# A change to a kernel

A Trainium2 kernel in raw Bass. Each change is traced through the code before it is run; then its result is given, and at the end why.

## The inputs

The reference program's inputs, by name, type and shape:

~~~text
L0_attn_hidden_states: float32 [8, 256, 256]
L0_attn_Wq: float32 [2048, 256]
L0_attn_Wk: float32 [2048, 256]
L0_attn_Wv: float32 [2048, 256]
L0_attn_Wg: float32 [2048, 256]
L0_attn_Wo: float32 [256, 2048]
L0_attn_Ws1: float32 [16, 256]
L0_attn_Ws2: float32 [1024, 16]
L0_attn_bs2: float32 [1024]
L0_attn_g_norm_weight: float32 [128]
L0_ffn_gate_W_packed: int32 [2048, 128]
L0_ffn_gate_scales: float32 [2048, 8]
L0_ffn_up_W_packed: int32 [2048, 128]
L0_ffn_up_scales: float32 [2048, 8]
L0_ffn_down_W_packed: int32 [256, 1024]
L0_ffn_down_scales: float32 [256, 64]
~~~

## The kernel

This version passes the check below. Parts that the changes do not touch are left out, as marked.

~~~python
from contextlib import ExitStack
import numpy as np
import concourse.bass as bass
from concourse import mybir
F32 = mybir.dt.float32
F32R = mybir.dt.float32r
F16 = mybir.dt.float16
I32 = mybir.dt.int32
ALU = mybir.AluOpType
ACT = mybir.ActivationFunctionType
AX_X = mybir.AxisListType.X
P = 128
B, T, D = 8, 256, 256
H, DK, DV, M = 16, 128, 128, 64
# ... lines 15 to 17 left out
BP = B // 2
TOK = 2 * T
KT = D // P
NT = TOK // P
# ... lines 22 to 26 left out
STEPS = HP * BP
# ... lines 28 to 32 left out
def build(nc, x, w_qkvg, w_packed, w_scaled, w_slot, w_slot1, g_norm, rope_tab, out):
    with ExitStack() as ctx:
# ... lines 35 to 38 left out
        acc = sb("acc", [P, BP * NT, D])
        xh = sb("xh", [P, KT, B * T], F32R)
        xl = sb("xl", [P, KT, B * T], F32R)
        wqk = [sb(f"wqk_{s}", [P, KT, 512], F32R) for s in ("hi", "lo")]
        wvg = [sb(f"wvg_{s}", [P, KT, 512], F32R) for s in ("hi", "lo")]
        wgu = [sb(f"wgu_{s}", [P, KT, 512], F32R) for s in ("hi", "lo")]
        wod = [sb(f"wod_{s}", [P, 4, D], F32R) for s in ("hi", "lo")]
        raw = sb("raw", [P, KT * 1024])
# ... lines 47 to 51 left out
        h1 = sb("h1", [SLOT_K, BP, TOK], F32R)
# ... lines 53 to 56 left out
        ident = sb("ident", [P, P])
        esT = [sb(f"esT{i}", [P, TOK]) for i in range(2)]
        enzT = [sb(f"enzT{i}", [P, TOK]) for i in range(2)]
        esJ = sb("esJ", [P, NT, P])
# ... lines 61 to 64 left out
        vS = [sb(f"vS{i}", [P, NT, 256]) for i in range(2)]
        G = [sb(f"G{i}", [P, NT * 256]) for i in range(2)]
# ... lines 67 to 72 left out
        og = sb("og", [P, NT * 256])
# ... lines 74 to 87 left out
        bns = sb("bns", [P, NT, 6])
        mv = sb("mv", [P, NT, 2])
        bank = [ctx.enter_context(nc.psum_tensor(f"bank{i}", [P, 512], F32)) for i in range(8)]
        pj = bank[0:4]
        sc = bank[4:6]
        rg = bank[6:8]
        x_in = [sem(f"x_in{i}") for i in range(BP)]
# ... lines 95 to 99 left out
        vg_full, qk_full, ffn_full = sem("vg_full"), sem("qk_full"), sem("ffn_full")
        xT_full, h1_full = sem("xT_full"), sem("h1_full")
        ws2_hi = sem("ws2_hi")
        scales_set, out_w, gn_half = sem("scales_set"), sem("out_w"), sem("gn_half")
        A_off, W_off, v_ready, gtanh, p_ready, osq_done = (
            sem("A_off"), sem("W_off"), sem("v_ready"), sem("gtanh"), sem("p_ready"), sem("osq_done"))
        ogT_hi, ff_sq, ff_tanh, inter_hi = sem("ogT_hi"), sem("ff_sq"), sem("ff_tanh"), sem("inter_hi")
        swapped, es_ready, J_ready, w_hi = sem("swapped"), sem("es_ready"), sem("J_ready"), sem("w_hi")
        xh_done, h1_done, ws1_hi = sem("xh_done"), sem("h1_done"), sem("ws1_hi")
        A_diag, W_diag, G_ready, okz_done, mx_done = (
            sem("A_diag"), sem("W_diag"), sem("G_ready"), sem("okz_done"), sem("mx_done"))
        ssum_done, rs_done, rs2_done, ms_done, msn_done, mse_done, scal_done = (
            sem("ssum_done"), sem("rs_done"), sem("rs2_done"), sem("ms_done"), sem("msn_done"),
            sem("mse_done"), sem("scal_done"))
        og_done, ogT_lo, acc_done, qe_ready = sem("og_done"), sem("ogT_lo"), sem("acc_done"), sem("qe_ready")
        ff_arg, ff_gelu, inter_done = sem("ff_arg"), sem("ff_gelu"), sem("inter_done")
        cos_done, sin_done, clip_done, scan_done, enz_ready = (
            sem("cos_done"), sem("sin_done"), sem("clip_done"), sem("scan_done"), sem("enz_ready"))
        code_step = sem("code_step")
        ws2_lo, h1_lo = sem("ws2_lo"), sem("h1_lo")
        bn_done, mv_done, var_done, xn_done, xl_done = (
            sem("bn_done"), sem("mv_done"), sem("var_done"), sem("xn_done"), sem("xl_done"))
        mlp_w, down_w = sem("mlp_w"), sem("down_w")
        roped, sub_done, inter_lo, pow_done, w_lo = (
            sem("roped"), sem("sub_done"), sem("inter_lo"), sem("pow_done"), sem("w_lo"))
        const_set, consts, ws1_lo, xpow_done = sem("const_set"), sem("consts"), sem("ws1_lo"), sem("xpow_done")
        x_rows = x.rearrange("b (n p) d -> p (b n) d", p=P)
        out_rows = out.rearrange("b (n p) d -> p (b n) d", p=P)
# ... lines 128 to 134 stand in the diff
        def wait(eng, s, value):
            if not isinstance(value, int) or value > 0:
                eng.wait_ge(s, value)
        def tokens(bp, tile=None):
            return slice(bp * TOK, (bp + 1) * TOK) if tile is None else slice(
                bp * TOK + tile * P, bp * TOK + (tile + 1) * P)
        def sc_bank(bp, kind, i=0):
            return sc[(SC_STEP * bp + SC_SLOTS[kind][i]) % 2]
        def each_stage(eng, stage):
            for bp in range(BP):
                stage(0, bp, bp == 0, False)
            with eng.Fori(1, HP - 1) as hp:
                for bp in range(BP):
                    stage(hp, bp, False, False)
            for bp in range(BP):
                stage(HP - 1, bp, False, bp == BP - 1)
        def three(pe, dst, stat, mov, start, stop):
            pe.matmul(dst, stat[0], mov[0], start=start, stop=False)
# ... lines 153 to 156 left out
        def _(sp):
            for bp in range(BP):
                sp.dma_start(acc[:, bp * NT:(bp + 1) * NT, :],
                             x_rows[:, bp * NT:(bp + 1) * NT, :]).then_inc(x_in[bp], 16)
# ... lines 161 to 176 left out
            for bp in range(BP):
                sp.wait_ge(acc_done, 2 * ((HP - 1) * BP + bp + 1))
                sp.dma_start(out_rows[:, bp * NT:(bp + 1) * NT, :],
                             acc[:, bp * NT:(bp + 1) * NT, :]).then_inc(out_sent, 16)
            sp.wait_ge(out_sent, 16 * BP)
        @block.tensor
        def _(pe):
            def project_vg(n, bp, hp, i, free):
# ... lines 185 to 188 left out
                for k in range(KT):
                    mm = three(pe, pj[i][:, :], [a[:, k, tokens(bp, i)] for a in xhl],
                               [w[:, k, :] for w in wvg], k == 0, k == KT - 1)
                mm.then_inc(vg_full, 1)
            def project_qk(n, bp, hp, i):
                if i == 0:
                    wait(pe, w_lo, 4 * hp + W_QK + 1)
                pe.wait_ge(G_ready, 4 * n + i + 1)
                for k in range(KT):
                    mm = three(pe, pj[i][:, :], [w[:, k, i * P:(i + 1) * P] for w in wqk],
                               [a[:, k, tokens(bp)] for a in xhl], k == 0, k == KT - 1)
                mm.then_inc(qk_full, 1)
            def mlp_up(st, bp, hp, i):
# ... lines 202 to 205 left out
                for k in range(KT):
                    mm = three(pe, pj[i][:, :], [w[:, k, col:col + P] for w in wgu],
                               [a[:, k, tokens(bp)] for a in xhl], k == 0, k == KT - 1)
                mm.then_inc(ffn_full, 1)
            def slot_scores(n, bp, hp):
                if bp == 0:
                    pe.wait_ge(ws2_lo, 4 * hp + 4)
                pe.matmul(sc_bank((bp - 1) % BP, "S")[:, :] if n is not None else sc[1][:, :],
                          ws2[:, :], h1[:, bp, :], start=True, stop=True).then_inc(S_full, 1)
            def slot_transpose(dst, src):
                for i in range(NT):
                    mm = pe.transpose(dst[:, i * P:(i + 1) * P], src[:, i * P:(i + 1) * P], ident[:, :])
                mm.then_inc(E_full, 1)
# ... lines 219 to 228 left out
            def slot_reads(st):
                pe.wait_ge(A_off, 4 * st + 4)
                pe.wait_ge(J_ready, 2 * st + 1)
                for b in range(2):
                    for h in range(2):
                        a = At[2 * h + b]
                        c = b * 256 + h * M
                        pe.matmul(rg[0][:, c:c + M], a[:, 0, :], esJ[:, 2 * b, h * M:(h + 1) * M],
                                  start=True, stop=True)
                        c += P
                        pe.matmul(rg[0][:, c:c + M], a[:, 1, :], esJ[:, 2 * b, h * M:(h + 1) * M],
                                  start=True, stop=False)
                        mm = pe.matmul(rg[0][:, c:c + M], a[:, 2, :], esJ[:, 2 * b + 1, h * M:(h + 1) * M],
                                       start=False, stop=True)
                mm.then_inc(ok_full, 1)
# ... lines 244 to 251 left out
            def values(st, bp, b):
                for h in range(2):
                    pe.wait_ge(W_off, 4 * st + 2 * h + b + 1)
                    w = Wt[2 * h + b]
                    v0 = vS[bp % 2][:, 2 * b, h * DV:(h + 1) * DV]
                    v1 = vS[bp % 2][:, 2 * b + 1, h * DV:(h + 1) * DV]
                    c = h * DV
                    pe.matmul(rg[b][:, c:c + DV], w[:, 0, :], v0, start=True, stop=True)
                    c += 256
                    pe.matmul(rg[b][:, c:c + DV], w[:, 1, :], v0, start=True, stop=False)
                    mm = pe.matmul(rg[b][:, c:c + DV], w[:, 2, :], v1, start=False, stop=True)
                mm.then_inc(o_full, 1)
            def gated_transpose(done):
                pe.wait_ge(og_done, 2 * done)
                for h in range(2):
                    for i in range(NT):
                        mm = pe.transpose(rg[h][:, i * P:(i + 1) * P],
                                          og[:, i * 256 + h * DV:i * 256 + (h + 1) * DV], ident[:, :])
                    mm.then_inc(ogT_full, 1)
            def outputs(done, b, hp, free_okz):
                if b == 0:
                    pe.wait_ge(ogT_hi, 2 * done)
                    pe.wait_ge(ogT_lo, 2 * done)
                    pe.wait_ge(inter_lo, 2 * done)
                    wait(pe, w_lo, 4 * hp + W_OD + 1)
                elif free_okz is not None:
                    pe.wait_ge(okz_done, free_okz)
                for tt in range(2):
                    cols = slice((2 * b + tt) * P, (2 * b + tt + 1) * P)
                    for s in range(4):
                        src = ogT if s < 2 else inter
                        mm = three(pe, rg[1 - b][:, tt * D:(tt + 1) * D],
                                   [src[u][s % 2][:, cols] for u in range(2)],
                                   [w[:, s, :] for w in wod], s == 0, s == 3)
                mm.then_inc(out_full, 1)
# ... lines 287 to 297 stand in the diff
                pe.wait_ge(xh_done, KT * (bp + 1))
                for k in range(KT):
                    mm = three(pe, dst[:, :], [w[:, k, :] for w in ws1_s],
                               [a[:, k, tokens(bp)] for a in xhl], k == 0, k == KT - 1)
                mm.then_inc(h1_full, 1)
            pe.wait_ge(consts, 1)
            transpose_x(0)
# ... lines 305 to 339 stand in the diff
                mlp_up(st, bp, hp, 0)
                mlp_up(st, bp, hp, 1)
# ... lines 342 to 347 stand in the diff
                    pe.wait_ge(A_off, 4 * st + 3)
                    slot_scores(st, nbp, nhp)
                if not first:
# ... lines 351 to 360 stand in the diff
                slot_reads(st)
                if not first:
                    outputs(st, 0, php, None)
                if not last:
                    project_vg(st + 1, nbp, nhp, 2, True)
                if not first:
                    outputs(st, 1, php, st + 1)
# ... lines 368 to 380 stand in the diff
                        pe.wait_ge(qe_ready, st + 1)
                        pe.wait_ge(A_off, 4 * st + 4)
                    elif i > 1:
                        pe.wait_ge(W_off, 4 * st + i - 1)
                    elif not last:
                        pe.wait_ge(clip_done, st + 2)
# ... lines 387 to 393 stand in the diff
                if not last:
                    pe.wait_ge(es_ready, st + 2)
                    slot_transpose(sc_bank(bp, "E", 0), esT[nbp % 2])
# ... lines 397 to 402 stand in the diff
            outputs(STEPS, 0, HP - 1, None)
            outputs(STEPS, 1, HP - 1, None)
        @block.scalar
        def _(act):
            def split_hi(hp, which):
                if which == W_VG:
                    wait(act, vg_full, 16 * hp)
                    act.wait_ge(raw_in, 16 * hp + 16)
                    dst, src = wvg[0][:, :, :], raw_k[:, :, 512:1024]
                elif which == W_QK:
                    wait(act, qk_full, 16 * hp)
                    act.wait_ge(raw_in, 16 * hp + 16)
                    dst, src = wqk[0][:, :, :], raw_k[:, :, 0:512]
                elif which == W_GU:
                    wait(act, ffn_full, 16 * hp)
                    act.wait_ge(mlp_w, 2 * hp + 2)
                    dst, src = wgu[0][:, :, :], mlp_raw
                else:
                    wait(act, out_full, 8 * hp)
                    act.wait_ge(out_w, hp + 1)
                    act.wait_ge(down_w, 2 * hp + 2)
                    dst, src = wod[0][:, :, :].rearrange("p s c -> p (s c)"), od_raw
                act.activation(dst, src, ACT.Copy).then_inc(w_hi, 1)
            def prepare_scales(hp):
# ... lines 427 to 432 stand in the diff
                wait(act, S_full, BP * hp)
                act.wait_ge(ws2_in, 16 * hp + 16)
                act.activation(ws2[:, :], ws2_raw[:, :], ACT.Copy).then_inc(ws2_hi, 1)
            def copy_v(n, par, i):
                act.wait_ge(vg_full, 4 * n + i + 1)
                if i == 0:
                    wait(act, o_full, 2 * (n - 1))
                act.activation(vS[par][:, i, :], pj[i][:, 0:256], ACT.Copy).then_inc(v_ready, 1)
                wait(act, G_ready, 4 * n + i - 1)
                act.activation(th[i % 2][:, :], pj[i][:, 256:512], ACT.Tanh, scale=0.5).then_inc(gtanh, 1)
            def swap_halves(n, i):
                act.wait_ge(qk_full, 4 * n + i + 1)
                wait(act, roped, 4 * n + i - 1)
                act.activation(xs[i % 2][0:64, :], pj[i][64:128, :], ACT.Copy)
                act.activation(xs[i % 2][64:128, :], pj[i][0:64, :], ACT.Copy).then_inc(swapped, 1)
            def slot_exp(n, par):
                act.wait_ge(clip_done, n + 1)
                act.activation(esT[par][:, :], esT[par][:, :], ACT.Exp).then_inc(es_ready, 1)
            def copy_J(n, which, src):
                act.wait_ge(E_full, 2 * n + which + 1)
                if which == 0:
                    wait(act, ok_full, n)
                    act.activation(esJ[:, :, :].rearrange("p n m -> p (n m)"), src, ACT.Copy).then_inc(J_ready, 1)
                else:
                    wait(act, okz_done, n)
                    act.activation(enzJ[:, :], src, ACT.Copy).then_inc(J_ready, 1)
# ... lines 459 to 462 left out
            def square_o(st, b):
                act.wait_ge(o_full, 2 * st + b + 1)
                wait(act, ms_done, 2 * st + b)
                act.activation(osq[:, :], rg[b][:, :], ACT.Square).then_inc(osq_done, 1)
            def gated_hi(done, h):
                act.wait_ge(ogT_full, 2 * (done - 1) + h + 1)
                wait(act, out_full, 2 * (done - 1))
                act.activation(ogT[0][h][:, :], rg[h][:, :], ACT.Copy).then_inc(ogT_hi, 1)
# ... lines 471 to 481 left out
                act.activation(inter[0][e][:, :], ffb[e][:, :], ACT.Copy).then_inc(inter_hi, 1)
            def x_hi(bp):
                for k in range(KT):
                    act.wait_ge(xT_full, KT * bp + k + 1)
                    act.activation(xh[:, k, tokens(bp)], rg[k][:, :], ACT.Copy).then_inc(xh_done, 1)
            def inner_copy(bp, src):
                act.wait_ge(h1_full, bp + 1)
                for g in range(2):
                    rows = slice(g * GROUP, g * GROUP + RANK)
                    act.activation(h1[rows, bp, :], src[rows, :], ACT.Copy).then_inc(h1_done, 1)
            act.wait_ge(ws1_in, 16)
            for k in range(KT):
                ins = act.activation(ws1_s[0][:, k, :], ws1[:, k, :], ACT.Copy)
            ins.then_inc(ws1_hi, 1)
            act.wait_ge(const_set, 4)
            split_hi(0, W_VG)
            x_hi(0)
# ... lines 499 to 522 stand in the diff
                a_args = (A_diag, A_off, At, bp, "A", st)
                w_args = (W_diag, W_off, Wt, bp, "W", st)
                more = not (isinstance(hp, int) and hp == HP - 1)
                off_diagonal(*a_args, 0, SCALE)
                off_diagonal(*a_args, 1, SCALE)
                gate_square(st, 0)
                gate_tanh(st, 0)
                if bp == 1:
                    split_hi(hp, W_OD)
                if bp == 3 and more:
# ... lines 533 to 538 stand in the diff
                    slot_exp(st + 1, npar)
                if not first:
                    gated_hi(st, 0)
# ... lines 542 to 551 stand in the diff
                    copy_v(st + 1, npar, 2)
                    copy_v(st + 1, npar, 3)
                hidden_hi(st, 0)
                hidden_hi(st, 1)
                if not last:
# ... lines 557 to 562 stand in the diff
                    if i == 1 and bp == 3 and more:
# ... lines 564 to 569 stand in the diff
                    copy_J(st + 1, 1, sc_bank(bp, "E", 1)[:, :])
                square_o(st, 1)
            each_stage(act, stage)
            gated_hi(STEPS, 0)
            gated_hi(STEPS, 1)
        @block.vector
        def _(dve):
            cos = rope[:, 0, :].unsqueeze(1).to_broadcast([P, 2, T])
            sin = rope[:, 1, :].unsqueeze(1).to_broadcast([P, 2, T])
            def two(ap):
                return ap.rearrange("p (b t) -> p b t", b=2)
            def diagonal(full, done, dst, bp, kind, st, i, mask, used):
                dve.wait_ge(full, 4 * st + i + 1)
                wait(dve, *used)
                src = sc_bank(bp, kind, i)[:, 0:3 * P].rearrange("p (n t) -> p n t", n=3)
                dve.tensor_tensor(dst[i][:, 0:3:2, :], src[:, 0:3:2, :], mask[:, :, :], ALU.mult).then_inc(done, 1)
            def sum_squares(st, b):
                dve.wait_ge(osq_done, 2 * st + b + 1)
# ... lines 588 to 604 left out
            def gate_o(par, b):
                for q in range(4):
                    c = slice((4 * b + q) * P, (4 * b + q + 1) * P)
                    ins = dve.scalar_tensor_tensor(
                        out=og[:, c], in0=rg[b][:, q * P:(q + 1) * P], scalar=scal[:, 4 * b + q:4 * b + q + 1],
                        in1=G[par][:, c], op0=ALU.mult, op1=ALU.mult)
                ins.then_inc(og_done, 1)
            def gated_lo(done, h):
                dve.wait_ge(ogT_hi, 2 * (done - 1) + h + 1)
                wait(dve, out_full, 2 * (done - 1))
                dve.tensor_tensor(ogT[1][h][:, :], rg[h][:, :], ogT[0][h][:, :].bitcast(F32),
                                  ALU.subtract).then_inc(ogT_lo, 1)
            def clip(n, par, src):
# ... lines 618 to 620 left out
                dve.tensor_scalar(esT[par][:, :], src, CLAMP, -CLAMP, ALU.min, ALU.max).then_inc(clip_done, 1)
            def gate_g(n, par, i):
                dve.wait_ge(gtanh, 4 * n + i + 1)
                if i == 0:
                    wait(dve, og_done, 2 * (n - 1))
                dve.scalar_tensor_tensor(out=G[par][:, i * 256:(i + 1) * 256], in0=th[i % 2][:, :], scalar=1.0,
                                         in1=pj[i][:, 256:512], op0=ALU.add, op1=ALU.mult).then_inc(G_ready, 1)
            def cumulate(n, par):
                dve.wait_ge(es_ready, n + 1)
                wait(dve, E_full, 2 * (n - 1))
                wait(dve, qe_ready, n - 1)
                for b in range(2):
                    c = slice(b * T, (b + 1) * T)
                    dve.tensor_tensor_scan(enzT[par][:, c], esT[par][:, c], esT[par][:, c], 0.0,
                                           ALU.add, ALU.max).then_inc(scan_done, 1)
            def invert(n, par, b):
                dve.wait_ge(scan_done, 2 * n + b + 1)
                c = slice(b * T, (b + 1) * T)
                dve.reciprocal(enzT[par][:, c], enzT[par][:, c]).then_inc(enz_ready, 1)
            def softmax_in(st):
                dve.wait_ge(ok_full, st + 1)
                dve.wait_ge(J_ready, 2 * st + 2)
                wait(dve, pT_full, st)
                wait(dve, ssum_done, st)
                dve.tensor_tensor(sm[:, :], rg[0][:, :], enzJ[:, :], ALU.mult).then_inc(okz_done, 1)
                dve.wait_ge(okz_done, st + 1)
# ... lines 647 to 660 left out
            def add_share(done, bp, b):
                dve.wait_ge(out_full, 2 * (done - 1) + b + 1)
                wait(dve, acc_done, 2 * (done - 1) + b)
                a = acc[:, bp * NT + 2 * b:bp * NT + 2 * b + 2, :].rearrange("p n c -> p (n c)")
                dve.tensor_tensor(a, rg[1 - b][:, :], a, ALU.add).then_inc(acc_done, 1)
# ... lines 666 to 678 left out
            def slot_query(st, par):
                dve.wait_ge(pT_full, st + 1)
                wait(dve, W_full, 4 * st)
                dve.tensor_tensor(qe[:, :], rg[1][:, :], enzT[par][:, :], ALU.mult).then_inc(qe_ready, 1)
# ... lines 683 to 688 left out
            def decode(hp, part):
                if part == 0:
                    dve.wait_ge(packed_in, 16 * hp + 16)
                    ins = dve.tensor_scalar(packed[:, :], packed[:, :], 0xFF, None, ALU.bitwise_and)
                else:
                    dve.wait_ge(code_step, 5 * hp + part)
                if part == 1:
                    ins = dve.scalar_tensor_tensor(out=codes[:, :], in0=packed[:, :], scalar=12, in1=packed[:, :],
                                                   op0=ALU.logical_shift_left, op1=ALU.bitwise_or)
                if part == 2:
                    ins = dve.tensor_scalar(packed[:, :], codes[:, :], 9, 0x0E000E00, ALU.logical_shift_left,
                                            ALU.bitwise_and)
                if part == 3:
                    ins = dve.tensor_scalar(codes[:, :], codes[:, :], 12, -0x7FFF8000, ALU.logical_shift_left,
                                            ALU.bitwise_and)
                if part == 4:
                    ins = dve.tensor_tensor(packed[:, :], packed[:, :], codes[:, :], ALU.bitwise_or)
                ins.then_inc(code_step, 1)
            def normalise(bp):
                dve.wait_ge(x_in[bp], 16)
                wait(dve, mv_done, NT * bp)
                wait(dve, xn_done, bp)
                for i in range(NT):
                    dve.bn_stats(bns[:, i, :], acc[:, bp * NT + i, :]).then_inc(bn_done, 1)
                for i in range(NT):
                    dve.wait_ge(bn_done, bp * NT + i + 1)
                    if i == 0 and bp:
                        dve.wait_ge(xpow_done, bp)
                    dve.bn_aggr(mv[:, i, :], bns[:, i, :]).then_inc(mv_done, 1)
# ... lines 718 to 727 stand in the diff
                for k in range(KT):
                    dve.wait_ge(xh_done, KT * bp + k + 1)
                    dve.tensor_tensor(xl[:, k, tokens(bp)], rg[k][:, :], xh[:, k, tokens(bp)].bitcast(F32),
                                      ALU.subtract).then_inc(xl_done, 1)
            def slot_lo(hp):
                rows = slice(GROUP, 2 * GROUP)
                dve.wait_ge(ws2_hi, hp + 1)
                dve.tensor_tensor(ws2[rows, :], ws2_raw[rows, :], ws2[rows, :].bitcast(F32),
                                   ALU.subtract).then_inc(ws2_lo, 4)
            def inner_lo(bp, src):
                dve.wait_ge(h1_done, 2 * bp + 2)
                dve.tensor_tensor(h1[2 * GROUP:2 * GROUP + RANK, bp, :], src[0:RANK, :],
                                  h1[0:RANK, bp, :].bitcast(F32), ALU.subtract).then_inc(h1_lo, 1)
            normalise(0)
            x_lo(0)
# ... lines 743 to 768 stand in the diff
                more = not (isinstance(hp, int) and hp == HP - 1)
                a_args = (A_full, A_diag, At, bp, "A", st)
                w_args = (W_full, W_diag, Wt, bp, "W", st)
                if bp == 3 and more:
                    slot_lo(hp + 1)
                diagonal(*a_args, 0, mask_a, (ok_full, st))
# ... lines 775 to 783 stand in the diff
                diagonal(*a_args, 2, mask_a, (ok_full, st))
                if not first:
                    gate_o(npar, 1)
# ... lines 787 to 792 stand in the diff
                if not first:
                    gated_lo(st, 0)
                gate_gelu(st, 1)
# ... lines 796 to 806 stand in the diff
                    add_share(st, pbp, 0)
                if bp == 2 and more:
                    decode(hp + 1, 2)
                if bp == 3 and more:
                    decode(hp + 1, 4)
                if not last:
                    invert(st + 1, npar, 1)
                    gate_g(st + 1, npar, 2)
                softmax_sum(st)
                softmax_inverse(st)
                if not first:
                    add_share(st, pbp, 1)
                if not last:
                    gate_g(st + 1, npar, 3)
                slot_query(st, par)
                if bp == 1 and more:
                    decode(hp + 1, 0)
                if not last:
# ... lines 825 to 834 stand in the diff
                if bp == 2 and more:
                    decode(hp + 1, 3)
            each_stage(dve, stage)
            sum_squares(STEPS - 1, 1)
            norm_arg(STEPS)
            gate_scale(STEPS)
            gate_o((BP - 1) % 2, 0)
            gate_o((BP - 1) % 2, 1)
            gated_lo(STEPS, 0)
            gated_lo(STEPS, 1)
            add_share(STEPS, BP - 1, 0)
            add_share(STEPS, BP - 1, 1)
        @block.gpsimd
        def _(pool):
            def split_lo(hp, which):
                pool.wait_ge(w_hi, 4 * hp + which + 1)
                if which == W_VG:
                    dst, src, hi = wvg[1][:, :, :], raw_k[:, :, 512:1024], wvg[0][:, :, :]
# ... lines 853 to 860 left out
            def dequantise(hp, which):
# ... lines 862 to 864 left out
                if which == W_GU:
                    pool.wait_ge(w_lo, 4 * hp + W_QK + 1)
                    for k in range(KT):
# ... lines 868 to 873 left out
            def rotate(n, i):
                pool.wait_ge(cos_done, 4 * n + i + 1)
                pool.wait_ge(sin_done, 4 * n + i + 1)
                wait(pool, A_full, 4 * n)
                pool.tensor_tensor(qkT[:, i, :], ra[i % 2][:, :], xs[i % 2][:, :], ALU.add).then_inc(roped, 1)
# ... lines 879 to 892 left out
            pool.memset(ident[:, :], 0.0)
            pool.memset(mask_a[:, :, :], SCALE).then_inc(const_set, 1)
            pool.memset(mask_w[:, :, :], 1.0).then_inc(const_set, 1)
            pool.memset(h1[0:2 * GROUP, :, :].bitcast(F32), 1.0).then_inc(const_set, 1)
            pool.wait_ge(const_set, 3)
            pool.memset(h1[2 * GROUP:, :, :].bitcast(F32), 0.0).then_inc(const_set, 1)
            pool.wait_ge(const_set, 4)
            pool.affine_select(out=ident[:, :], in_=ident[:, :], compare_op=ALU.not_equal, fill=1.0, base=0,
                               pattern=[[-1, P]], channel_multiplier=1)
            for m in (mask_a, mask_w):
                ins = pool.affine_select(out=m[:, :, :], in_=m[:, :, :], compare_op=ALU.is_ge, fill=0.0, base=0,
                                         pattern=[[0, 2], [1, P]], channel_multiplier=-1)
            ins.then_inc(consts, 1)
            def x_pow(bp):
                pool.wait_ge(var_done, bp + 1)
                if bp:
                    pool.wait_ge(xn_done, bp)
                pool.tensor_tensor(rstd[:, 0:NT], mse[:, 0:NT], mhalf[:, 0:NT], ALU.pow).then_inc(xpow_done, 1)
            x_pow(0)
            pool.wait_ge(ws1_hi, 1)
            pool.tensor_tensor(ws1_s[1], ws1, ws1_s[0].bitcast(F32), ALU.subtract).then_inc(ws1_lo, 1)
# ... lines 914 to 929 stand in the diff
                    split_lo(hp, W_OD)
                if bp == 3 and more:
# ... lines 932 to 937 stand in the diff
                hidden_lo(st, 1)
                if not last:
                    for i in range(4):
                        rotate(st + 1, i)
                        if i == 1 and bp == 3 and more:
                            split_lo(hp + 1, W_GU)
            each_stage(pool, stage)
            norm_pow(STEPS)
def lay_out(a):
    c = np.ascontiguousarray
    def heads(w):
        return w.reshape(HP, 2, P, P, KT).transpose(0, 3, 4, 1, 2)
    q, k, v, g = (heads(a[f"L0_attn_{n}"]) for n in ("Wq", "Wk", "Wv", "Wg"))
    qk = np.stack([q, k], axis=4).reshape(HP, P, KT, 512)
    vg = np.stack([v, g], axis=3).reshape(HP, P, KT, 512)
    qkvg = np.concatenate([qk, vg], axis=3).reshape(HP, P, KT * 1024)
    def units(w):
        return w.reshape(HP, P, 2, w.shape[1]).transpose(0, 3, 2, 1).reshape(HP, w.shape[1], 2 * P)
# ... lines 956 to 963 left out
    slot1 = np.zeros((P, KT, P), a["L0_attn_Ws1"].dtype)
    for g in range(0, SLOT_K, GROUP):
        slot[:, g:g + RANK] = a["L0_attn_Ws2"].reshape(HP, P, RANK).transpose(0, 2, 1)
        slot[:, g + RANK] = a["L0_attn_bs2"].reshape(HP, P)
        slot1[:, :, g:g + RANK] = a["L0_attn_Ws1"].reshape(RANK, P, KT).transpose(1, 2, 0)
# ... lines 969 to 988 left out
~~~

## The check

Each version is built for the chip and then run in the instruction-level simulator with its race detector on. The run must end, and the outputs must be finite and agree with the reference within bounds. A version can fail by a data race, a semaphore race, a deadlock, NaN or inf, wrong values, a read of memory that it has not written, or a refusal by the build. The simulator fills memory that was never written with NaN and refuses most reads of bytes that still belong to an earlier tile.

## Change 1, to the kernel above

~~~diff
--- before.py
+++ after.py
@@ -128,7 +128,8 @@
         raw_k = raw[:, :].rearrange("p (k n) -> p k n", k=KT)
         mlp_raw = raw[:, 0:1024].rearrange("p (k n) -> p k n", k=KT)
         od_raw = raw[:, 1024:2048]
-        xn = og[:, :].rearrange("p (n d) -> p n d", n=NT)
+        xn = [og[:, :].rearrange("p (n d) -> p n d", n=NT), G[1][:, :].rearrange("p (n d) -> p n d", n=NT),
+              vS[1][:, :, :], og[:, :].rearrange("p (n d) -> p n d", n=NT)]
         ws1 = osq[:, 0:KT * P].rearrange("p (k n) -> p k n", k=KT)
         ws1_s = [ogT[s][0][:, 0:KT * P].rearrange("p (k n) -> p k n", k=KT) for s in range(2)]
         xhl = (xh, xl)
@@ -287,11 +288,20 @@
             def transpose_x(bp):
                 pe.wait_ge(xn_done, bp + 1)
                 for k in range(KT):
-                    if bp:
-                        pe.wait_ge(xh_done, KT * (bp - 1) + k + 1)
-                        pe.wait_ge(xl_done, KT * (bp - 1) + k + 1)
+                    if bp == 1:
+                        pe.wait_ge(xh_done, k + 1)
+                        pe.wait_ge(xl_done, k + 1)
+                    if bp == 2 and k == 0:
+                        pe.wait_ge(h1_done, 4)
+                        pe.wait_ge(h1_lo, 2)
+                    if bp == 2 and k == 1:
+                        pe.wait_ge(J_ready, 2)
+                    if bp == 3 and k == 0:
+                        pe.wait_ge(okz_done, 1)
+                    if bp == 3 and k == 1:
+                        pe.wait_ge(qe_ready, 1)
                     for i in range(NT):
-                        mm = pe.transpose(rg[k][:, i * P:(i + 1) * P], xn[:, i, k::KT], ident[:, :])
+                        mm = pe.transpose(rg[k][:, i * P:(i + 1) * P], xn[bp][:, i, k::KT], ident[:, :])
                     mm.then_inc(xT_full, 1)
             def slot_inner(bp, dst):
                 pe.wait_ge(xl_done, KT * (bp + 1))
@@ -305,35 +315,27 @@
             pe.wait_ge(ws1_lo, 1)
             slot_inner(0, sc[0])
             for i in range(NT):
+                if i == 3:
+                    pe.wait_ge(h1_lo, 1)
+                    pe.wait_ge(h1_done, 2)
+                    slot_scores(None, 0, 0)
                 project_vg(0, 0, 0, i, False)
-            pe.wait_ge(h1_lo, 1)
-            pe.wait_ge(h1_done, 2)
-            slot_scores(None, 0, 0)
             transpose_x(1)
+            project_qk(0, 0, 0, 0)
+            project_qk(0, 0, 0, 1)
             pe.wait_ge(es_ready, 1)
             slot_transpose(sc[0], esT[0])
-            pe.wait_ge(enz_ready, 2)
-            slot_transpose(sc[1], enzT[0])
-            pe.wait_ge(J_ready, 1)
-            slot_inner(1, sc[0])
-            for i in range(4):
-                project_qk(0, 0, 0, i)
-            transpose_x(2)
-            pe.wait_ge(J_ready, 2)
-            slot_inner(2, sc[1])
-            transpose_x(3)
-            pe.wait_ge(h1_done, 4)
-            pe.wait_ge(h1_lo, 2)
-            slot_inner(3, sc[0])
+            project_qk(0, 0, 0, 2)
+            slot_inner(1, rg[0])
+            project_qk(0, 0, 0, 3)
             def stage(hp, bp, first, last):
                 st = 4 * hp + bp
                 nbp = (bp + 1) % BP
                 nhp = hp + 1 if bp == BP - 1 else hp
                 php = hp - 1 if bp == 0 else hp
                 for i in (0, 1):
-                    if first:
-                        pe.wait_ge(h1_done, 2 * (BP - i))
-                        pe.wait_ge(h1_lo, BP - i)
+                    if first and i == 1:
+                        pe.wait_ge(clip_done, 1)
                     else:
                         pe.wait_ge(J_ready, 2 * st + i + 1)
                     scores(st, bp, i, hp)
@@ -342,6 +344,9 @@
                 for i in (2, 3):
                     pe.wait_ge(A_off, 4 * st + i - 1)
                     scores(st, bp, i, hp)
+                if first:
+                    pe.wait_ge(enz_ready, 2)
+                    slot_transpose(rg[1], enzT[0])
                 mlp_up(st, bp, hp, 2)
                 mlp_up(st, bp, hp, 3)
                 if not last:
@@ -351,10 +356,12 @@
                     gated_transpose(st)
                 if not last:
                     project_vg(st + 1, nbp, nhp, 0, True)
+                if first:
+                    transpose_x(2)
+                if not last:
                     project_vg(st + 1, nbp, nhp, 1, True)
                 if first:
-                    pe.wait_ge(xl_done, KT * BP)
-                    pe.wait_ge(xh_done, KT * BP)
+                    slot_inner(2, rg[1])
                 else:
                     pe.wait_ge(ogT_hi, 2 * st - 1)
                     pe.wait_ge(ogT_lo, 2 * st - 1)
@@ -368,13 +375,19 @@
                 if not last:
                     project_vg(st + 1, nbp, nhp, 3, True)
                 pe.wait_ge(p_ready, st + 1)
-                wait(pe, acc_done, 2 * st - 1)
+                if first:
+                    pe.wait_ge(h1_done, 6)
+                    pe.wait_ge(h1_lo, 3)
+                else:
+                    pe.wait_ge(acc_done, 2 * st - 1)
                 for i in range(NT):
                     mm = pe.transpose(rg[1][:, i * P:(i + 1) * P], sm[:, i * P:(i + 1) * P], ident[:, :])
                 mm.then_inc(pT_full, 1)
                 if not last:
                     project_qk(st + 1, nbp, nhp, 0)
                 for i in range(4):
+                    if first and i == 2:
+                        transpose_x(3)
                     if not last and i != 1:
                         project_qk(st + 1, nbp, nhp, max(i, 1))
                     if i == 0:
@@ -387,7 +400,7 @@
                     slot_weights(st, bp, i)
                 pe.wait_ge(v_ready, 4 * st + 4)
                 if first:
-                    pe.wait_ge(okz_done, 1)
+                    slot_inner(3, rg[1])
                 else:
                     pe.wait_ge(acc_done, 2 * st)
                 values(st, bp, 0)
@@ -397,6 +410,9 @@
                     pe.wait_ge(W_off, 4 * st + 4)
                     pe.wait_ge(enz_ready, 2 * (st + 2))
                     slot_transpose(sc_bank(bp, "E", 1), enzT[nbp % 2])
+                if first:
+                    pe.wait_ge(h1_done, 8)
+                    pe.wait_ge(h1_lo, 4)
                 values(st, bp, 1)
             each_stage(pe, stage)
             gated_transpose(STEPS)
@@ -427,6 +443,7 @@
                 act.wait_ge(scaled_in, 16 * hp + 16)
                 act.activation(scaled[:, 0:512], scaled[:, 0:512], ACT.Copy, scale=2.0 ** 14)
                 act.activation(scaled[:, 512:768], scaled[:, 512:768], ACT.Copy, scale=2.0 ** 13).then_inc(scales_set, 1)
+            def prepare_out(hp):
                 act.wait_ge(w_lo, 4 * hp + W_QK + 1)
                 act.activation(od_raw[:, 0:512], scaled[:, 768:1280], ACT.Copy, scale=gn[:, 0:1]).then_inc(out_w, 1)
             def split_slot(hp):
@@ -499,24 +516,24 @@
             split_slot(0)
             inner_copy(0, sc[0])
             split_hi(0, W_QK)
-            for i in range(NT):
-                copy_v(0, 0, i)
+            prepare_scales(0)
+            copy_v(0, 0, 0)
+            copy_v(0, 0, 1)
+            copy_v(0, 0, 2)
             slot_exp(0, 0)
-            x_hi(1)
-            copy_J(0, 0, sc[0][:, :])
-            copy_J(0, 1, sc[1][:, :])
-            inner_copy(1, sc[0])
-            for i in range(4):
-                swap_halves(0, i)
-            x_hi(2)
-            inner_copy(2, sc[1])
-            x_hi(3)
-            inner_copy(3, sc[0])
+            copy_v(0, 0, 3)
             act.wait_ge(const_in, 32)
             act.activation(gn[:, :], gn[:, :], ACT.Copy, scale=0.5).then_inc(gn_half, 1)
             act.wait_ge(gn_half, 1)
-            prepare_scales(0)
+            prepare_out(0)
+            x_hi(1)
+            swap_halves(0, 0)
+            swap_halves(0, 1)
+            copy_J(0, 0, sc[0][:, :])
             split_hi(0, W_GU)
+            swap_halves(0, 2)
+            inner_copy(1, rg[0])
+            swap_halves(0, 3)
             def stage(hp, bp, first, last):
                 st = 4 * hp + bp
                 npar = (bp + 1) % 2
@@ -533,6 +550,8 @@
                     split_hi(hp + 1, W_VG)
                 off_diagonal(*a_args, 2, SCALE)
                 off_diagonal(*a_args, 3, SCALE)
+                if first:
+                    copy_J(0, 1, rg[1][:, :])
                 gate_square(st, 1)
                 gate_tanh(st, 1)
                 if not last:
@@ -542,10 +561,16 @@
                     gated_hi(st, 1)
                 if not last:
                     copy_v(st + 1, npar, 0)
+                if first:
+                    x_hi(2)
+                if not last:
                     copy_v(st + 1, npar, 1)
+                if first:
+                    inner_copy(2, rg[1])
                 if bp == 3 and more:
                     split_hi(hp + 1, W_QK)
                     prepare_scales(hp + 1)
+                    prepare_out(hp + 1)
                 act.wait_ge(sub_done, st + 1)
                 act.activation(sm[:, :], sm[:, :], ACT.Exp).then_inc(p_ready, 1)
                 if not last:
@@ -557,6 +582,8 @@
                     swap_halves(st + 1, 0)
                     swap_halves(st + 1, 1)
                 for i in range(4):
+                    if first and i == 2:
+                        x_hi(3)
                     if not last and i > 1:
                         swap_halves(st + 1, i)
                     off_diagonal(*w_args, i, 1.0)
@@ -564,6 +591,8 @@
                         split_hi(hp + 1, W_GU)
                     if i == 1 and bp == 2 and more:
                         split_slot(hp + 1)
+                if first:
+                    inner_copy(3, rg[1])
                 square_o(st, 0)
                 if not last:
                     copy_J(st + 1, 0, sc_bank(bp, "E", 0)[:, :])
@@ -718,10 +747,8 @@
                 dve.wait_ge(mv_done, (bp + 1) * NT)
                 dve.tensor_scalar(mse[:, 0:NT], mv[:, :, 1], EPS, None, ALU.add).then_inc(var_done, 1)
                 dve.wait_ge(xpow_done, bp + 1)
-                if bp:
-                    dve.wait_ge(xT_full, KT * bp)
                 for i in range(NT):
-                    ins = dve.tensor_scalar(xn[:, i, :], acc[:, bp * NT + i, :], mv[:, i, 0:1],
+                    ins = dve.tensor_scalar(xn[bp][:, i, :], acc[:, bp * NT + i, :], mv[:, i, 0:1],
                                             rstd[:, i:i + 1], ALU.subtract, ALU.mult)
                 ins.then_inc(xn_done, 1)
             def x_lo(bp):
@@ -743,26 +770,24 @@
             normalise(1)
             slot_lo(0)
             inner_lo(0, sc[0])
-            for i in range(NT):
-                gate_g(0, 0, i)
+            gate_g(0, 0, 0)
+            decode(0, 0)
+            gate_g(0, 0, 1)
+            decode(0, 1)
+            gate_g(0, 0, 2)
             clip(0, 0, sc[1][:, :])
+            decode(0, 2)
+            gate_g(0, 0, 3)
+            decode(0, 3)
+            decode(0, 4)
             x_lo(1)
             cumulate(0, 0)
-            invert(0, 0, 0)
-            invert(0, 0, 1)
-            inner_lo(1, sc[0])
             dve.wait_ge(const_in, 32)
             for i in range(4):
                 rope_cos(0, i)
                 rope_sin(0, i)
-            normalise(2)
-            x_lo(2)
-            inner_lo(2, sc[1])
-            normalise(3)
-            for part in range(5):
-                decode(0, part)
-            x_lo(3)
-            inner_lo(3, sc[0])
+                if i == 2:
+                    inner_lo(1, rg[0])
             def stage(hp, bp, first, last):
                 st = 4 * hp + bp
                 par, npar, pbp = bp % 2, (bp + 1) % 2, (bp - 1) % BP
@@ -775,9 +800,13 @@
                 if not first:
                     sum_squares(st - 1, 1)
                 diagonal(*a_args, 1, mask_a, (ok_full, st))
-                if not first:
+                if first:
+                    invert(0, 0, 0)
+                else:
                     norm_arg(st)
                 gate_arg(st, 0)
+                if first:
+                    invert(0, 0, 1)
                 if not first:
                     gate_scale(st)
                     gate_o(npar, 0)
@@ -787,6 +816,8 @@
                 gate_gelu(st, 0)
                 diagonal(*a_args, 3, mask_a, (ok_full, st))
                 hidden(st, 0)
+                if first:
+                    normalise(2)
                 gate_arg(st, 1)
                 if not last:
                     clip(st + 1, npar, sc_bank(bp, "S")[:, :])
@@ -796,11 +827,17 @@
                 if not first:
                     gated_lo(st, 1)
                 hidden(st, 1)
+                if first:
+                    x_lo(2)
                 if not last:
                     gate_g(st + 1, npar, 0)
                     cumulate(st + 1, npar)
                     gate_g(st + 1, npar, 1)
+                if first:
+                    inner_lo(2, rg[1])
                 softmax_in(st)
+                if first:
+                    normalise(3)
                 if not last:
                     invert(st + 1, npar, 0)
                 if not first:
@@ -825,10 +862,14 @@
                     rope_cos(st + 1, 0)
                     rope_sin(st + 1, 0)
                 for i in range(4):
+                    if first and i == 2:
+                        x_lo(3)
                     diagonal(*w_args, i, mask_w, (o_full, 2 * st))
                     if not last and i:
                         rope_cos(st + 1, i)
                         rope_sin(st + 1, i)
+                if first:
+                    inner_lo(3, rg[1])
                 sum_squares(st, 0)
                 if bp == 1 and more:
                     decode(hp + 1, 1)
@@ -914,16 +955,18 @@
             split_lo(0, W_VG)
             x_pow(1)
             split_lo(0, W_QK)
-            for i in range(4):
-                rotate(0, i)
-            x_pow(2)
-            x_pow(3)
             dequantise(0, W_GU)
+            rotate(0, 0)
+            rotate(0, 1)
             split_lo(0, W_GU)
+            rotate(0, 2)
+            rotate(0, 3)
             def stage(hp, bp, first, last):
                 st = 4 * hp + bp
                 more = not (isinstance(hp, int) and hp == HP - 1)
-                if not first:
+                if first:
+                    x_pow(2)
+                else:
                     norm_pow(st)
                 if bp == 1:
                     dequantise(hp, W_OD)
@@ -932,6 +975,8 @@
                     split_lo(hp + 1, W_VG)
                     split_lo(hp + 1, W_QK)
                 subtract_max(st)
+                if first:
+                    x_pow(3)
                 if bp == 3 and more:
                     dequantise(hp + 1, W_GU)
                 hidden_lo(st, 0)
~~~

### Trace

1. The diff, hunk by hunk.
- `xn` becomes a list: og, G[1], vS[1], og for bp 0..3.
- `transpose_x`: waits are per bp (xh/xl_done; h1_done/h1_lo; J_ready; okz_done; qe_ready); it reads `xn[bp]` into rg[k].
- PE prologue: `slot_scores` moves before `project_vg` i=3; `slot_inner(1, rg[0])`; bp 2, 3 and the enzT transpose leave; the first-stage score waits change.
- PE first stage: `slot_transpose(rg[1], enzT[0])`, `transpose_x(2)`, `slot_inner(2, rg[1])`, h1 waits before pT, `transpose_x(3)`, `slot_inner(3, rg[1])`, h1 waits before `values(st, bp, 1)`.
- ACT: `prepare_out` is split off; the prologue is reordered; `copy_J(0,1,rg[1])`, `x_hi(2/3)`, `inner_copy(2/3)` enter the first stage.
- DVE: the `xT_full` wait in `normalise` is dropped; decode is interleaved; invert, normalise, x_lo and inner_lo for bp 2, 3 enter the first stage.
- Pool: dequantise precedes rotate; `x_pow(2)`, `x_pow(3)` enter the first stage.

2. Shapes. NT=4, D=256, KT=2. G[1] is [P,1024], viewed [P,4,256]; vS[1] is [P,4,256]. Both are plain F32, as og is. No space is added.

3. xn[1]=G[1]. DVE `normalise(1)` writes it, and PE `transpose_x(1)` reads it after xn_done>=2. The next write is `gate_g(1,1,0)`, which waits gtanh>=5. That follows vg_full>=5, incremented by a matmul issued after the transposes. The Trainium skill, page "PSUM — Partial Sum Buffer", states that matmuls start and complete in program order, so the chain holds.

4. xn[2]=vS[1]. `normalise(2)` writes, and `transpose_x(2)` waits xn_done>=3, then reads `xn[2][:, i, k::KT]` for all i=0..3. The PE order is `project_vg(1,..,0)`, `transpose_x(2)`, `project_vg(1,..,1)`. On ACT, `copy_v(1, 1, 0)` writes `vS[1][:, 0, :]` after `vg_full >= 5`. Its other wait, `wait(act, o_full, 2*(n-1))`, has value 0 and is skipped. Is the write to vS[1][:,0,:] ordered after the transposes read it? vg_full=5 comes from `project_vg(1,..,0)`, which is issued before `transpose_x(2)`. The `xT_full` wait is in `x_hi(2)`, which stands after `copy_v(1,1,0)` on ACT. Earlier ACT waits (`copy_J(0,1)` E_full>=2, `slot_exp(1)` clip_done>=2) come from instructions before `transpose_x(2)`. Nothing orders the copy after the read.

5. Could the read instead be ordered after the copy? The `transpose_x(2)` waits are xn_done>=3, h1_done>=4, h1_lo>=2 (k=0) and J_ready>=2 (k=1). All four ACT/DVE sources precede `copy_v(1,1,0)`, and none depends on v_ready=5. The ACT write of vS[1][:,0,0:256] and the PE reads of vS[1][:,0,k::2] are therefore unordered in both directions, a data race in SBUF. In time, the copy may start once vg_full has reached 5 and `slot_exp(1)` is past, and the k=1 transpose of i=0 follows four transposes after the k=0 one.

6. DVE's write of vS[1] against the copy. `normalise(2)` precedes `clip(1)` on DVE, and ACT `slot_exp(1)` waits clip_done>=2 before `copy_v(1,1,0)`. That pair is ordered through the DVE queue, so the write-write side is not the open one. `copy_v(1,1,1..3)` wait vg_full>=6.., which follow the transposes on PE, and they are closed.

7. Can a deadlock stop the run before step 4? Prologue, ACT: `prepare_scales(0)` waits only scaled_in. `slot_exp(0)` needs clip_done=1. The DVE clip follows `gate_g(0,0,2)`, whose gtanh>=3 comes from `copy_v(0,0,2)`, earlier on ACT; the tanh wait there is G_ready>=1. S_full=1 comes from `slot_scores` before `project_vg` i=3, needing h1_lo=1, h1_done=2 and ws2_lo=4, all issued earlier. `prepare_out(0)` needs w_lo>=W_QK+1 from Pool `split_lo(0,W_QK)`, which needs `split_hi(0,W_QK)`, earlier on ACT. No cycle appears here.

8. Prologue continued. `split_hi(0,W_GU)` waits mlp_w>=2 from `dequantise(0,W_GU)`. Its remaining waits are left out of the printed code. Decode parts 0..4 and scales_set both come earlier on their engines. `project_qk(0,..,2)` waits G_ready>=3. DVE `rope_cos/rope_sin` bodies are left out; `swap_halves(0,2)` waits roped>=1, from `rotate(0,0)` after dequantise, which does not need ACT beyond that point. Pool `split_lo(0,W_GU)` needs w_hi from `split_hi(0,W_GU)`, placed before `swap_halves(0,2)`. `slot_inner(1, rg[0])` waits xl_done and xh_done >=4, which frees rg[0]. `inner_lo(1)` after rope i=2 needs h1_done>=4 from `inner_copy(1)`, placed after `swap_halves(0,2)` and before `swap_halves(0,3)`, whose wait is roped>=2. The printed lines progress.

9. sc banks at first stage. SC_SLOTS is left out. i=0 waits J_ready>=1 (sc[0] copied by `copy_J(0,0)`), and i=1 waits clip_done>=1 (sc[1] read). This fits if score 0 uses sc[0] and score 1 uses sc[1]. `slot_transpose(sc[0], esT[0])` follows the h1_lo/h1_done waits on PE, so the earlier readers of sc[0] are finished.

10. rg[1] in the first stage. `slot_transpose(rg[1], enzT[0])` waits enz_ready>=2. The DVE inverts need scan_done, and they follow diagonals 0 and 1, whose scores are already issued. rg[1] was freed by the waits in `slot_inner(1)`. `copy_J(0,1)` waits E_full>=2; `transpose_x(2)` k=1 waits J_ready>=2. `slot_inner(2)` waits xl/xh_done>=6, which also frees rg[0] for `slot_reads`. The pT transposes wait h1_done>=6, h1_lo>=3. The chain is closed at each handover.

11. `normalise(2)` and Pool. It needs xpow_done>=3 from `x_pow(2)`, first in Pool's stage, which waits var_done>=3. Pool reaches it after `rotate(0,3)`. `x_pow(3)` follows `subtract_max(0)`; DVE `normalise(3)` follows `softmax_in(0)`, which holds the okz/mx steps (its tail is left out). No cycle shows.

12. xn[3]=og without the xT_full wait. og was read by `transpose_x(0)`; DVE passed xh_done waits in `x_lo(0)`, which imply xT_full>=2. The later `gate_o` write lies in stage 1, after `x_lo(3)`, whose xh_done>=8 implies xT_full>=8. Both sides are covered.

13. bp 3 on rg. `transpose_x(3)` waits okz_done>=1 for rg[0] and qe_ready>=1 for rg[1]. `slot_inner(3, rg[1])` waits xl/xh_done>=8 and so frees rg[0] for `values(0,0,0)`. `values(..,1)` waits h1_done>=8, h1_lo>=4. ACT `x_hi(3)` at i=2 comes after off_diagonal 0 and 1, whose weights PE issued before `transpose_x(3)`. On PE `slot_scores` for bp 1 reads h1[:,1]; the h1_done>=4 wait comes later, in `transpose_x(2)`. Its `A_off >= 3` wait follows `inner_copy(1)` on the ACT queue, and A_off's dependence on DVE's diagonal lies in left-out lines, so the `inner_lo(1)` side is a possible gap only.

14. Weighing. The unordered pair of steps 4 and 5, `copy_v(1,1,0)` writing vS[1][:,0,:] against `transpose_x(2)` reading it, exists on every schedule and is met in the first stage. No deadlock is found ahead of it on the printed lines. The gap in step 13 is only possible and would be of the same kind. The forecast is that the race detector reports a data race on vS[1], before any wrong values are compared.

Verdict before the run: it fails with a data race (chance of passing: 4 in 100).

### Result

The version failed with a data race.

~~~text
RaceCondition: Single-core race (core 0)
WRITE(vS1) without proper synchronization with prior op READ(vS1) which is PE instruction #125, but this WRITE is only synchronized with PE instructions through #124.
Prior Instruction I-273 :  PE Matmult wait:S[h1_lo]>=2 out=[dt.float32@bank6_set:[[512, 128], [1, 128]]] in=[dt.float32@ident_set:[[128, 128], [1, 128]], dt.float32@vS1_set:[[1024, 128], [2, 128]]] start_tensor_calc=True stop_tensor_calc=True is_transpose=True tile_size=(128, 128) tile_position=(0, 0) 
Current Instruction I-3143 : ACT Activation wait:S[vg_full]>=5 out=[dt.float32@vS1_set:[[1024, 128], [1, 256]]] in=[dt.float32@bank0_set:[[512, 128], [1, 256]], 0, 1, 0] func=ActivationFunctionType.Copy  update:S[v_ready]++1
~~~

## Trying a fix

Steps 4 and 5 found this. The message's WRITE(vS1), waiting `vg_full`>=5, is `copy_v(1, 1, 0)`; PE instruction #125 is `transpose_x(2)` reading `xn[2]`. The copy needs an order after the i=0 transposes of both k, which `x_hi(2)` supplies through `xT_full`>=6.

~~~diff
--- before.py
+++ after.py
@@ -560,9 +560,8 @@
                     gated_hi(st, 0)
                     gated_hi(st, 1)
+                if first:
+                    x_hi(2)
                 if not last:
                     copy_v(st + 1, npar, 0)
-                if first:
-                    x_hi(2)
-                if not last:
                     copy_v(st + 1, npar, 1)
                 if first:
~~~

`x_hi(2)` waits `xT_full`>=6 before `copy_v(1, 1, 0)` on the same queue, so every read of vS[1] precedes the write. The transposes need `J_ready`>=2 and `h1_done`>=4, both issued earlier on ACT, and `xn_done`>=3, ahead of `clip(1)` on DVE. None needs `v_ready` 5, so no cycle arises and no count changes. Left-out waits and aliases could hide a second fault, but a pass is more likely. Chance of passing: 83 in 100.

The patched version passed the check.

The patched version passed: the race is gone, no second fault showed and the run ends, though it was not run on a chip. The patch cures the fault. `copy_v(1, 1, 0)` gives up its overlap with `transpose_x(2)`, even with the i=1 to 3 transposes, which read other bytes. Putting `transpose_x(2)` before `project_vg(st + 1, nbp, nhp, 0, True)` on PE is another place to mend, untested. No printed line changes outside the first stage.

## Why change 1 failed

The deciding rule comes from the Trainium skill, "Trainium Architecture — The Big Picture": engines run in parallel and are ordered only by semaphores, and unsynchronised access to the same memory is a real hazard. Before the change `xn` was `og` alone, so `copy_v` never touched transpose input.

A chip could be harmed too (not run). V values could replace normalised x before PE reads them, corrupting `xh` and `xl` for the first 128 tokens of bp 2.

The trace in hindsight. Steps 4 and 5 decided it and hold. The possible gap that step 13 raises and step 14 repeats is not there: printed lines close it.

Step 4's "Nothing orders the copy" passed over the left-out waits of `gate_square` and `gate_tanh`; the message confirms it. Steps 8, 9 and 11 rested on left-out lines (`dequantise`, the rope bodies, `SC_SLOTS`, the tail of `softmax_in`). The patched version keeps those lines, and its run ends.

The possible gap in step 13, `inner_lo(1)` against `slot_scores`, also stands unchanged there and was not reported. Step 13 missed the wait that closes it: in the first stage PE passes `pe.wait_ge(enz_ready, 2)` before `slot_scores`, and `enz_ready` reaches 2 at `invert(0, 0, 1)`, which follows `inner_lo(1, rg[0])` on the DVE queue.

To carry over. When a change borrows a live buffer as scratch, find the owner's next write to those bytes. Check that a wait, the write's own or one passed earlier on its queue, covers the last scratch read. The increment must come from that read itself, as `xT_full` does here, or from something ordered after it, not from an instruction issued before it.
